# A change to a kernel

A Trainium2 kernel in Tile for eight cores. Each change is traced through the code before it is run; then its result is given, and at the end why.

## The inputs

From the reference program:

~~~python
kernel_name = 'mk_early_fusion_d1_tok_img256_r4_aef951'
~~~

The reference program's inputs, by name, type and shape, before any split over the cores:

~~~text
x: bfloat16 [4, 64, 56, 56]
txt: bfloat16 [4, 77, 64]
L0_tok_W1: bfloat16 [576, 64]
L0_tok_b1: bfloat16 [64]
L0_tok_W2: bfloat16 [64, 576]
L0_tok_b2: bfloat16 [576]
L0_tok_W3: bfloat16 [576, 64]
L0_tok_b3: bfloat16 [64]
L0_attn_W_Q: bfloat16 [64, 64]
L0_attn_W_V: bfloat16 [64, 64]
L0_attn_W_O: bfloat16 [64, 64]
L0_ffn_gate_w: bfloat16 [64, 8]
L0_ffn_gate_b: bfloat16 [8]
L0_ffn_W1: bfloat16 [8, 64, 128]
L0_ffn_b1: bfloat16 [8, 128]
L0_ffn_W2: bfloat16 [8, 128, 64]
L0_ffn_b2: bfloat16 [8, 64]
~~~

## The kernel

This version passes the check below. Parts that the changes do not touch are left out, as marked.

~~~python
import math
import numpy as np
import concourse.bass as bass
from concourse import mybir
from concourse.replica_groups import PhysicalAddress, get_dma_mask_from_physical, logical_to_physical_core_id
F32 = mybir.dt.float32
F16 = mybir.dt.float16
BF16 = mybir.dt.bfloat16
I32 = mybir.dt.int32
ACT = mybir.ActivationFunctionType
ALU = mybir.AluOpType
AX = mybir.AxisListType
ENG = mybir.EngineType
T = 3213
NI = 112
NT = 7
NP = NI + NT
NJ = 14
NC = NP * NJ
BOUNDS = [0, 401, 803, 1204, 1606, 2007, 2409, 2810, 3212, 3213]
W57 = 57
NS_SYNC = 7
C_CN, C_MK, C_MF, C_OH, C_EP, C_IN = 0, 140, 280, 392, 518, 532
C_O126 = 546
C_RSV = C_O126 + NP
C_RB = C_RSV + 126
C_B1 = C_RB + 126
C_BS = C_B1 + NJ
C_BB = C_BS + NJ
C_B2 = C_BB + NJ
C_HM = C_B2 + NJ
C_CT = C_HM + 2
C_END = C_CT + 140
H_TRIG, H_PM, H_IV = 0, 1792, 1792 + 126
H_TRI = H_IV + 19 * NJ
H_END = H_TRI + 128
def input_shard_spec():
    b = ("core_a", "core_b")
    return {"x": (b, None, None, None), "txt": (b, None, None)}
def _tokens(half):
    tok = np.full((NP, NJ), -1, np.int64)
    for p in range(NI):
        tok[p] = 1568 * half + 14 * p + np.arange(NJ)
    if half == 1:
        for p in range(NT):
            tok[NI + p, :11] = 3136 + 11 * p + np.arange(11)
    return tok
# ... lines 48 to 50 left out
        bc = 2**lev
# ... lines 52 to 78 left out
        def put(c, a):
            a = a.reshape(a.shape[0], -1)
            f[: a.shape[0], c : c + a.shape[1]] = a
# ... lines 82 to 133 left out
def _ns_schedule():
    l, cs = 2e-9, []
    for it in range(17):
        if it < 16:
            le = max(l, 0.02)
            a = le + 1.0
            c = 4.0 / (a * a)
            l = min(c * l * (a - l), c * le)
        else:
            a, c = 2.0, 1.0
        cs.append((a, c))
    return cs
def kernel(tc, ins, outs):
# ... lines 147 to 151 left out
    with (
        tc.tile_pool(name="cst", bufs=1) as cst,
        tc.tile_pool(name="wk", bufs=1) as wk,
        tc.tile_pool(name="ch", bufs=2) as ch,
        tc.tile_pool(name="ps2", bufs=2, space=bass.MemoryType.PSUM) as ps2,
        tc.tile_pool(name="ps1", bufs=2, space=bass.MemoryType.PSUM) as ps1,
        tc.tile_pool(name="psy", bufs=2, space=bass.MemoryType.PSUM) as psy,
    ):
        def pbig(name):
            return ps2.tile([128, 2, 512], F32, name=name, tag="big")
        def phalf(name):
            return psy.tile([128, 512], F32, name=name, tag="y")
        def pone(name, dt=F32):
            return ps1.tile([128, 512 if dt == F32 else 1024], dt, name=name, tag="one")
        V, G_, S_ = nc.vector, nc.gpsimd, nc.scalar
        mm = nc.tensor.matmul
        x = ins["x"]
        idf = cst.tile([128, 128], F32, name="idf")
        wq = cst.tile([64, 64], BF16, name="wq")
        sm_x = cst.tile([128, 28, 56], BF16, name="sm_x")
        hm = cst.tile([128, 2], F32, name="hm")
        halo = cst.tile([128, 1, 56], BF16, name="halo")
        w1s = cst.tile([128, 9, 64], BF16, name="w1s")
        w2 = cst.tile([64, 576], BF16, name="w2")
        w3s = cst.tile([128, 9, 64], BF16, name="w3s")
        b1 = cst.tile([64, 1], BF16, name="b1")
        b2r = cst.tile([128, 9], BF16, name="b2r")
        b3 = cst.tile([64, 1], BF16, name="b3")
        txt = cst.tile([77, 64], BF16, name="txt")
        wv = cst.tile([64, 64], BF16, name="wv")
        wo = cst.tile([64, 64], BF16, name="wo")
        ph = cst.tile([128, H_END], F16, name="ph")
        pf = cst.tile([128, C_END], F32, name="pf")
        fw1 = cst.tile([128, 8, 128], BF16, name="fw1")
        fw2 = cst.tile([128, 8, 64], BF16, name="fw2")
        gw = cst.tile([65, 8], BF16, name="gw")
        fb2 = cst.tile([8, 64], BF16, name="fb2")
        b2v = ins["L0_tok_b2"][:].rearrange("(c k) -> c k", k=9)
        xs = x[0, :, bass.ds(half * 28, 28), :]
        xh = x[0, :, bass.ds(28 - half, 1), :]
        def load_pairs(eng, dst, src):
            s = src.rearrange("(c k) o -> c (k o)", k=9)
            eng.dma_start(out=dst[0:64].rearrange("p k o -> p (k o)"), in_=s)
            eng.dma_start(out=dst[64:128, 0:8].rearrange("p k o -> p (k o)"), in_=s[:, 64:576])
        def phl(t, nm):
            return dict(out=t[:], in_=tb[nm][bass.ds(half, 1), :, :].rearrange("a p c -> (a p) c"))
# ... lines 198 to 220 left out
        NB = 1 + 31 * W57
        CH = 7 * W57
        warm = cst.tile([128, 512], BF16, name="warm")
        ones1 = cst.tile([1, 128], F32, name="ones1")
        dum = cst.tile([128, 4], F32, name="dum")
        dbuf = cst.tile([128, NB], BF16, name="dbuf")
        ebuf = cst.tile([128, NB], BF16, name="ebuf")
        idb = cst.tile([128, 128], BF16, name="idb")
        idh = cst.tile([128, 128], F16, name="idh")
        b1f = cst.tile([64, 1], F32, name="b1f")
        b2s = cst.tile([128, 9], F32, name="b2s")
        b3f = cst.tile([64, 1], F32, name="b3f")
        w2p = cst.tile([128, 9, 64], BF16, name="w2p")
        h1s = [cst.tile([128, 2, CH], F16, name=f"h1_{i}") for i in range(2)]
        wqf = cst.tile([64, 64], F32, name="wqf")
        cen = cst.tile([64, 64], F32, name="cen")
        cenh = cst.tile([128, 64], F16, name="cenh")
        i65 = cst.tile([128, 65], F16, name="i65")
        i65b = cst.tile([64, 65], BF16, name="i65b")
        qkw = cst.tile([128, 128], BF16, name="qkw")
        vw = cst.tile([128, 65], F16, name="vw")
        woT = cst.tile([64, 65], BF16, name="woT")
        mv = wk.tile([64, 65], F32, name="mv")
        eps = cst.tile([128, 1], F32, name="eps")
        blk = cst.tile([128, 2], BF16, name="blk")
        o64 = cst.tile([128, 2], BF16, name="o64")
        hT = cst.tile([128, NC + 2], F16, name="hT")
        hTj = hT[:, 0:NC].rearrange("p (j t) -> p j t", t=NP)
        rs_ = wk.tile([64, 1], F32, name="rs_")
        r1 = wk.tile([1, 2], F32, name="r1")
        alpha = wk.tile([64, 1], F32, name="alpha")
        nal = wk.tile([64, 1], F32, name="nal")
        cs = _ns_schedule()
        cas = [wk.tile([64, 1 if i <= NS_SYNC else 2, 64], F32, name=f"caI{i}") for i in range(17)]
        def rows(buf, p0, r0, n, s):
            a = 1 + r0 * W57 - s
            return buf[p0 : p0 + 64, a : a + n * W57].rearrange("p (r c) -> p r c", c=W57)[:, :, :56]
        def caI_src(i):
            return idf[0:64, 0:64].unsqueeze(1).to_broadcast([64, 1 if i <= NS_SYNC else 2, 64])
# ... lines 260 to 263 left out
        tri = ph[0:NP, H_TRI : H_TRI + NP]
        def pfc(c0, w):
            return pf[0:NP, c0 : c0 + NJ * w].rearrange("p (j g) -> p j g", g=w)
        def rsqrt_ops(xin, y, t):
            yi = y.bitcast(I32)
            yield V.tensor_scalar(out=yi, in0=xin.bitcast(I32), scalar1=1, scalar2=None, op0=ALU.logical_shift_right)
            yield V.tensor_scalar(out=yi, in0=yi, scalar1=-1, scalar2=0x5F3759DF, op0=ALU.mult, op1=ALU.add)
            for _ in range(2):
                yield V.tensor_tensor(out=t, in0=y, in1=y, op=ALU.mult)
                yield V.scalar_tensor_tensor(out=t, in0=t, scalar=-0.5, in1=xin, op0=ALU.mult, op1=ALU.mult)
                yield V.scalar_tensor_tensor(out=y, in0=t, scalar=1.5, in1=y, op0=ALU.add, op1=ALU.mult)
        HC = NC // 2
        every_ = [wk.tile([NP, 8, n * 64], BF16, name=f"every{i}") for i, n in enumerate((4, 6, 4))]
        qk = wk.tile([NP, NJ, 2, 64], BF16, name="qk")
        rt = wk.tile([NP, NJ, 2, 2, 64], BF16, name="rt")
        sqh = wk.tile([128, 834], BF16, name="sqh")
        hcc = wk.tile([128, 417], BF16, name="hcc")
        hcs = []
        sqq = wk.tile([128, 4, 417], BF16, name="sqq")
        st = wk.tile([NP, 3 * NJ], F32, name="st")
        rk = wk.tile([NP, 3 * NJ], F32, name="rk")
        rtmp = wk.tile([NP, 3 * NJ], F32, name="rtmp")
        nn = wk.tile([NP, 3 * NJ], F32, name="nn")
        n3 = wk.tile([NP, NJ, 2], F32, name="n3")
        rqk = wk.tile([NP, NJ, 2], F32, name="rqk")
        wi = wk.tile([NP, NJ, 2, 9], BF16, name="wi")
        v = wk.tile([NP, NJ, 65], F16, name="v")
        payload = wk.tile([19, 193], F32, name="payload")
        sgs = wk.tile([9, 2, 2, 64], F32, name="sgs")
        dq = wk.tile([NP, NJ, 64], F32, name="dq")
        dd = wk.tile([NP, NJ], F32, name="dd")
        A = wk.tile([NP, NJ, 10], F32, name="A")
        rsb = wk.tile([NP, 2, 65], F16, name="rsb")
        o16 = wk.tile([126, NP], F16, name="o16")
        rep8 = cst.tile([8, NJ, 8], BF16, name="rep8")
        b2sb = wk.tile([112, 64], F32, name="b2sb")
        b2bd = cst.tile([112, NJ, 64], F16, name="b2bd")
        x2T = wk.tile([128, NC], F16, name="x2T")
        D = wk.tile([NP, NJ, 9], F16, name="D")
        def token_qk(a):
            qq = pbig("qq")
            for k, (ja, n) in enumerate(((a * 7, 4), (a * 7 + 4, 3))):
                for jj in range(n):
                    mm(qq[0:NP, k, jj * 128 : jj * 128 + 128], lhsT=hTj[:, ja + jj, :], rhs=qkw[:], start=True, stop=True, skip_group_check=True)
            for k, (ja, n) in enumerate(((a * 7, 4), (a * 7 + 4, 3))):
                if True:
                    S_.copy(out=qk[:, ja : ja + n].rearrange("p j a c -> p (j a c)"), in_=qq[0:NP, k, 0 : n * 128])
            js = slice(a * 7, a * 7 + 7)
            G_.tensor_tensor(out=rt[:, js, :, 1, 32:64], in0=qk[:, js, :, 0:32], in1=tb4(a, 1, 32, 32), op=ALU.mult)
        def tb4(a, k, lo, n):
            return trig[:, k, a * 7 : a * 7 + 7, lo : lo + n].unsqueeze(2).to_broadcast([NP, 7, 2, n])
        def rt_ops(a):
            js = slice(a * 7, a * 7 + 7)
            yield V.tensor_tensor(out=rt[:, js, :, 0, :], in0=qk[:, js], in1=tb4(a, 0, 0, 64), op=ALU.mult)
            yield V.tensor_tensor(out=rt[:, js, :, 1, 0:32], in0=qk[:, js, :, 32:64], in1=tb4(a, 1, 0, 32), op=ALU.mult)
        def squares(a):
            qp = pbig("qp")
            for k in range(2):
                c0 = (2 * a + k) * 417
                mm(qp[:, k, 0:417], lhsT=qkw[:], rhs=hT[:, c0 : c0 + 417], start=True, stop=True)
            S_.activation(out=sqq[:, 2 * a : 2 * a + 2, :], in_=qp[:, :, 0:417], func=ACT.Square)
        def proj_h():
            for k, c0 in enumerate((0, 417)):
                hcp = phalf("hcp")
                for a in range(2):
                    mm(hcp[64 * a : 64 * a + 64, 0:417], lhsT=cenh[:], rhs=hT[:, a * HC + c0 : a * HC + c0 + 417], start=True, stop=True)
                hcs.append(hcp)
        def square_h():
            V.tensor_copy(hcc[:], hcs[0][:, 0:417])
            V.tensor_tensor(out=sqh[:, 0:417], in0=hcc[:], in1=hcc[:], op=ALU.mult)
            S_.activation(out=sqh[:, 417:834], in_=hcs[1][:, 0:417], func=ACT.Square)
        def proj_v():
            vp = [phalf("vp0"), phalf("vp1")]
            for j in range(NJ):
                mm(vp[j // 7][0:NP, (j % 7) * 65 : (j % 7) * 65 + 65], lhsT=hTj[:, j, :], rhs=vw[:], start=True, stop=True, skip_group_check=True)
            hpt["vp"] = vp
        with tc.manual_schedule(engines={ENG.PE, ENG.Activation, ENG.DVE, ENG.Pool}):
            V.memset(warm[:], 0.0)
            V.memset(ones1[:], 1.0)
            V.memset(dbuf[:, 0:1], 0.0)
            V.memset(dbuf[:, 1711:1712], 0.0)
            V.memset(dbuf[:, 56 : 56 + 30 * W57].rearrange("p (r c) -> p r c", c=W57)[:, :, 0:2], 0.0)
            V.memset(ebuf[:, 0 : 29 * W57].rearrange("p (r c) -> p r c", c=W57)[:, :, 0:3], 0.0)
            S_.activation(out=dum[:, 0:1], in_=warm[:, 0:1], func=ACT.Sigmoid)
            wp = pbig("wp")
            def spin(n, w=256):
                for _ in range(n):
                    mm(wp[:, 0, 0:w], lhsT=warm[:, 0:128], rhs=warm[:, 0:w], start=True, stop=True)
            spin(8)
            m0 = pone("m0")
            mm(m0[0:64, 0:64], lhsT=wq[:], rhs=wq[:], start=True, stop=True)
            spin(4)
            V.tensor_copy(idb[:], idf[:])
            a, c = cs[0]
            V.tensor_scalar(out=cas[0][:], in0=caI_src(0), scalar1=float(c * a), scalar2=None, op0=ALU.mult)
            V.tensor_reduce(out=rs_[:], in_=m0[0:64, 0:64], axis=AX.X, op=ALU.add, apply_absolute_value=True)
            tA = pone("tA", BF16)
            nc.tensor.transpose(m0[0:1, 64:128], rs_[:], idf[0:64, 0:64])
            nc.tensor.transpose(tA[0:64, 0:64], wq[:], idb[0:64, 0:64])
            spin(2)
            V.tensor_reduce(out=r1[:, 0:1], in_=m0[0:1, 64:128], axis=AX.X, op=ALU.max)
            V.reciprocal(r1[:, 1:2], r1[:, 0:1])
            mm(m0[0:64, 128:129], lhsT=ones1[:, 0:64], rhs=r1[:, 1:2], start=True, stop=True)
            spin(6)
            X = wk.tile([64, 64], F32, name="X", tag="X", bufs=2)
            N = wk.tile([64, 2, 64], F32, name="N", tag="N", bufs=2)
            V.tensor_scalar(out=nal[:], in0=m0[0:64, 128:129], scalar1=float(-c), scalar2=None, op0=ALU.mult)
            V.tensor_copy(alpha[:], m0[0:64, 128:129])
            V.scalar_tensor_tensor(out=N[:, 0, :], in0=m0[0:64, 0:64], scalar=nal[:], in1=cas[0][:, 0, :], op0=ALU.mult, op1=ALU.add)
            V.tensor_scalar(out=X[:], in0=tA[0:64, 0:64], scalar1=alpha[:], scalar2=None, op0=ALU.mult)
            for i in range(1, 17):
                a, c = cs[i]
                S_.activation(out=cas[i][:], in_=caI_src(i), func=ACT.Copy, scale=float(c * a))
            S_.copy(out=rows(ebuf, 0, 1, 28, 0), in_=sm_x[0:64])
            for buf, p0, r, s, m in ((dbuf, 0, 0, 0, 0), (ebuf, 0, 0, 0, 0), (dbuf, 64, 0, 1, 0), (dbuf, 0, 29, 0, 1), (dbuf, 64, 29, 1, 1)):
                G_.tensor_scalar(out=rows(buf, p0, r, 1, s), in0=halo[p0 : p0 + 64], scalar1=hm[p0 : p0 + 64, m : m + 1], scalar2=0.0, op0=ALU.mult, op1=ALU.add)
            G_.memset(w2p[64:128], 0.0)
            G_.memset(i65[64:128], 0.0)
            G_.memset(i65[0:64], 1.0 / 64)
            G_.memset(hTj[0:64, :, NI:NP], 0.0)
            G_.memset(hT[0:64, NC : NC + 2], 0.0)
            G_.memset(eps[:], 1e-5)
            G_.memset(blk[:], 0.0)
# ... lines 387 to 415 left out
            def ns_steps():
                nonlocal X, N
                for it in range(17):
                    a, c = cs[it]
                    NT_ = N[:, 0, :] if it <= NS_SYNC else N[:, 1, :]
                    last = it == 16
                    if not last:
                        a2, c2 = cs[it + 1]
                        caI = cas[it + 1]
                    w = 1 if it + 1 <= NS_SYNC else 2
                    Nn = None
                    if not last and it != NS_SYNC:
                        Tt = wk.tile([64, 2, 64], F32, name="Tt", bufs=2)
                        V.scalar_tensor_tensor(out=Tt[:, 0:w], in0=N[:, 0:w], scalar=float(-c2 * a), in1=caI[:, 0:w], op0=ALU.mult, op1=ALU.add)
                        n2 = pone("n2")
                        mm(n2[0:64, 0:64], lhsT=NT_, rhs=N[:, 0, :], start=True, stop=True)
                        if w == 2:
                            mm(n2[0:64, 64:128], lhsT=N[:, 0, :], rhs=NT_, start=True, stop=True)
                        Nn = wk.tile([64, 2, 64], F32, name="N", tag="N", bufs=2)
                        V.scalar_tensor_tensor(
                            out=Nn[:, 0:w].rearrange("p a c -> p (a c)"), in0=n2[0:64, 0 : 64 * w], scalar=float(c2 / c),
                            in1=Tt[:, 0:w].rearrange("p a c -> p (a c)"), op0=ALU.mult, op1=ALU.add,
                        )
                    xp_ = pone("xp_")
                    if last:
                        mm(xp_[0:64, 0:64], lhsT=X[:], rhs=NT_, start=True, stop=True)
                    else:
                        mm(xp_[0:64, 0:64], lhsT=NT_, rhs=X[:], start=True, stop=True)
                    if it == NS_SYNC:
                        mm(xp_[0:64, 64:128], lhsT=X[:], rhs=NT_, start=True, stop=True)
                        XX = wk.tile([64, 2, 64], F32, name="XX")
                        V.tensor_copy(XX[:].rearrange("p a c -> p (a c)"), xp_[0:64, 0:128])
                        yield
                        X = XX[:, 0, :]
                        n2 = pone("n2")
                        mm(n2[0:64, 0:64], lhsT=XX[:, 1, :], rhs=wqf[:], start=True, stop=True)
                        mm(n2[0:64, 64:128], lhsT=wqf[:], rhs=XX[:, 1, :], start=True, stop=True)
                        Nn = wk.tile([64, 2, 64], F32, name="N", tag="N", bufs=2)
                        V.scalar_tensor_tensor(out=Nn[:].rearrange("p a c -> p (a c)"), in0=n2[0:64, 0:128], scalar=float(-c2), in1=caI[:].rearrange("p a c -> p (a c)"), op0=ALU.mult, op1=ALU.add)
                    else:
                        X = wk.tile([64, 64], F32, name="X", tag="X", bufs=2)
                        V.tensor_copy(X[:], xp_[0:64, 0:64])
                    N = Nn
                    yield
                pk = pone("pk")
                mm(pk[0:64, 0:64], lhsT=cen[:], rhs=X[:], start=True, stop=True)
                S_.copy(out=qkw[0:64, 64:128], in_=pk[0:64, 0:64])
                yield
            h1t, hpt, tst, spt = {}, {}, {}, {}
            def spin3(n):
                w3p = pbig("w3p")
                for _ in range(n):
                    mm(w3p[:, 0, 0:256], lhsT=warm[:, 0:128], rhs=warm[:, 0:256], start=True, stop=True)
            def h1_mm(pr, lo, hi):
                if lo == 0:
                    h1t[pr] = [pbig("h1p"), None]
                h1p = h1t[pr][0]
                for q in range(lo, hi):
                    cc, m = q // 5, q % 5
                    buf, off, K, tap = pairs[m]
                    o = off + pr * 2 * CH + cc * CH
                    mm(h1p[0:64, cc, 0:CH], lhsT=w1s[0:K, tap, :], rhs=buf[0:K, o : o + CH], start=(m == 0), stop=(m == 4))
                if hi == 10:
                    h1 = h1s[pr]
                    S_.activation(out=h1[0:64], in_=h1p[0:64, :, 0:CH], func=ACT.Relu, bias=b1f[:])
                    h1t[pr][1] = h1
            def sp_mm(u):
                pr, m = u // 5, u % 5
                K, tap = pairs[m][2:]
                sp = pbig("sp")
                for cc in range(2):
                    mm(sp[0:K, cc, 0:CH], lhsT=w2p[:, tap : tap + K // 64, :].rearrange("p k c -> p (k c)"), rhs=h1t[pr][1][:, cc, :], start=True, stop=True)
                s = ch.tile([128, 2 * CH], F16, name="s", bufs=3)
                S_.activation(out=s[0:K].rearrange("p (a c) -> p a c", a=2), in_=sp[0:K, :, 0:CH], func=ACT.Sigmoid, bias=b2s[0:K, tap : tap + 1])
                spt[u] = s
            def ts_mul(u):
                pr, m = u // 5, u % 5
                buf, off, K, tap = pairs[m]
                n0 = off + pr * 2 * CH
                ts = ch.tile([128, 2 * CH], F16, name="ts", bufs=3)
                V.tensor_tensor(out=ts[0:K], in0=spt[u][0:K], in1=buf[0:K, n0 : n0 + 2 * CH], op=ALU.mult)
                tst[u] = ts
            def w3_mm(u):
                pr, m = u // 5, u % 5
                K, tap = pairs[m][2:]
                if m == 0:
                    hpt[pr] = [phalf("hp0"), phalf("hp1")]
                hp = hpt[pr]
                for cc in range(2):
                    mm(hp[cc][0:64, 0:CH], lhsT=w3s[0:K, tap, :], rhs=tst[u][0:K, cc * CH : (cc + 1) * CH], start=(m == 0), stop=(m == 4))
            def h_out(pr):
                for cc in range(2):
                    q = (pr * 2 + cc) * 28
                    o_ = hTj[0:64, :, q : q + 28].rearrange("p j (r u) -> p r u j", u=4)
                    i_ = hpt[pr][cc][0:64, 0:CH].rearrange("p (r c) -> p r c", c=W57)[:, :, :56].rearrange("p r (u j) -> p r u j", j=NJ)
                    if cc == 0 or pr == 0:
                        S_.activation(out=o_, in_=i_, func=ACT.Identity, bias=b3f[:])
                    else:
                        V.tensor_scalar(out=o_, in0=i_, scalar1=b3f[:], scalar2=None, op0=ALU.add)
# ... lines 515 to 527 left out
            def prep2():
                prep = hpt["prep"]
                mm(prep[0][0:64, 128:193], lhsT=wv[:], rhs=woT[:], start=True, stop=True, skip_group_check=True)
                S_.copy(out=mv[:], in_=prep[0][0:64, 128:193])
            def prep3():
                prep = hpt["prep"]
                mm(prep[0][0:64, 256:321], lhsT=cen[:], rhs=mv[:], start=True, stop=True, skip_group_check=True)
                S_.copy(out=vw[0:64], in_=prep[0][0:64, 256:321])
# ... lines 536 to 540 left out
            def tail_(u):
                w3_mm(u)
                if u % 5 == 4:
                    h_out(u // 5)
            def lead_(u):
                if u + 1 < 10:
                    ts_mul(u + 1)
                if u + 2 < 10:
                    sp_mm(u + 2)
            for u in range(10):
                if u < 9:
                    chunks.append(lambda u=u: lead_(u))
                chunks.append(lambda u=u: tail_(u))
            ns = ns_steps()
            next(ns)
            V.tensor_copy(rows(dbuf, 0, 1, 28, 0), sm_x[0:64])
            V.tensor_copy(rows(dbuf, 64, 1, 28, 1), sm_x[64:128])
            spin(7)
            next(ns)
            V.tensor_copy(rows(ebuf, 64, 1, 28, 55), sm_x[64:128])
            spin(2)
            live, nst = True, 2
            while chunks or live:
                if chunks:
                    chunks.pop(0)()
                if live and nst > NS_SYNC and chunks:
                    chunks.pop(0)()
                if live:
                    live = next(ns, "end") != "end"
                    nst += 1
            spin3(6)
            squares(0)
            squares(1)
            proj_h()
            square_h()
            token_qk(0)
            stp = pone("stp")
            sqf = sqq[:].rearrange("p a c -> p (a c)")
            for j in range(NJ):
                mm(stp[0:NP, 2 * j : 2 * j + 2], lhsT=sqf[:, j * NP : j * NP + NP], rhs=blk[:], start=True, stop=True, skip_group_check=True)
            for jj in range(7):
                mm(stp[0:NP, 2 * NJ + jj : 3 * NJ : 7], lhsT=sqh[:, jj * NP : jj * NP + NP], rhs=o64[:], start=True, stop=True, skip_group_check=True)
            token_qk(1)
            spin3(5)
# ... lines 585 to 639 left out
        slots = wk.tile([19, 8, 193], F32, name="slots")
        groups = [list(range(8))]
        with tc.collective(replica_groups=groups, shared_outs=[slots[:]], sems=1) as cc:
            (recv,) = cc.sems
            cc.remote_dma_broadcast_einops(slots[:], payload[:], remote_sem=recv, repeat="R p f -> S p R f")
            cc.wait_inc(recv, 16, acquire=[slots[:]])
        tots = wk.tile([19, 193], F32, name="tots")
        qrep = wk.tile([64, NJ, 9], F32, name="qrep")
        kT = wk.tile([64, 9], F32, name="kT")
        fbd = wk.tile([126, NJ, 9], F32, name="fbd")
        sbs = wk.tile([126, 2, 65], F32, name="sbs")
        bdm = wk.tile([126, 2, NJ, 65], F16, name="bdm")
        w10 = wk.tile([NP, NJ, 10], F32, name="w10")
        mean = wk.tile([NP, NJ], F32, name="mean")
        dev = wk.tile([NP, NJ, 10], F32, name="dev")
        var = wk.tile([NP, NJ], F32, name="var")
        mx = wk.tile([NP, NJ], F32, name="mx")
        am = wk.tile([NP, NJ, 10], F32, name="am")
        rs = wk.tile([NP, NJ], F32, name="rs")
        rst = wk.tile([NP, NJ], F32, name="rst")
        ee = wk.tile([NP, NJ, 10], F32, name="ee")
        Z = wk.tile([NP, NJ], F32, name="Z")
        pcw = wk.tile([NP, NJ, 9], F32, name="pcw")
        pc = wk.tile([NP, NJ], F32, name="pc")
        p9 = wk.tile([NP, NJ], F32, name="p9")
        dm = wk.tile([NP, NJ, 8], F32, name="dm")
        dTs = wk.tile([126, NP], F16, name="dTs")
        t1 = wk.tile([NP, NJ, 65], F16, name="t1")
        t2 = wk.tile([NP, NJ, 65], F16, name="t2")
        x2 = wk.tile([NP, NJ, 64], F16, name="x2")
        sq = wk.tile([NP, NJ, 64], BF16, name="sq")
        s2 = wk.tile([NP, 3, NJ], F32, name="s2")
        x2h = wk.tile([NP, NJ, 64], F16, name="x2h")
        H2 = [slice(0, 7), slice(7, 14)]
        def yv(a):
            return yp[a][0:NP, 0:455].rearrange("p (j c) -> p j c", c=65)
        def bc(t, js, n):
            return t[:, js].unsqueeze(2).to_broadcast([NP, 7, n])
        region = tc.manual_schedule(engines={ENG.PE, ENG.Activation, ENG.DVE, ENG.Pool})
        with region:
            pmv = slots[:].rearrange("p (b h) f -> p b h f", h=2)[:, bass.ds(pid // 2, 1)]
            V.tensor_tensor(out=tots[:].unsqueeze(1), in0=pmv[:, :, 0, :], in1=pmv[:, :, 1, :], op=ALU.add)
            ftp = pone("ftp")
            nc.tensor.transpose(ftp[0:64, 0:9], tots[0:9, 0:64], idf[0:9, 0:9])
            nc.tensor.transpose(ftp[0:64, 16:25], tots[0:9, 64:128], idf[0:9, 0:9])
            V.tensor_copy(qrep[:], ftp[0:64, 0:9].unsqueeze(1).to_broadcast([64, NJ, 9]))
            S_.copy(out=kT[:], in_=ftp[0:64, 16:25])
            sbp = pone("sbp")
            mm(sbp[0:126, 0:65], lhsT=pf[0:19, C_RSV : C_RSV + 126], rhs=tots[:, 128:193], start=True, stop=True)
            mm(sbp[0:126, 65:130], lhsT=pf[0:19, C_RB : C_RB + 126], rhs=tots[:, 128:193], start=True, stop=True)
            S_.copy(out=sbs[:].rearrange("p a c -> p (a c)"), in_=sbp[0:126, 0:130])
            fr = pone("fr")
            mm(fr[0:126, 0:9], lhsT=qrep[:].rearrange("p j g -> p (j g)"), rhs=kT[:], start=True, stop=True)
            V.tensor_tensor(out=fbd[:], in0=fr[0:126, 0:9].unsqueeze(1).to_broadcast([126, NJ, 9]), in1=pf[0:126, C_B1 : C_B1 + NJ].unsqueeze(2).to_broadcast([126, NJ, 9]), op=ALU.mult)
            ft = pone("ft")
            mm(ft[0:NP, 0:126], lhsT=pf[0:126, C_O126 : C_O126 + NP], rhs=fbd[:].rearrange("p j g -> p (j g)"), start=True, stop=True)
# ... lines 696 to 702 left out
            def spin2(n):
                for _ in range(n):
                    mm(sp2[:, 0:256], lhsT=warm[:, 0:128], rhs=warm[:, 0:256], start=True, stop=True)
# ... lines 706 to 719 left out
            def both(f):
                for js in H2:
                    f(js)
# ... lines 723 to 758 left out
            nc.tensor.transpose(dT[0:126, 0:NP], D[:].rearrange("p j g -> p (j g)"), idh[0:NP, 0:NP])
            S_.copy(out=dTs[:], in_=dT[0:126, 0:NP])
            for a, js in enumerate(H2):
                V.tensor_tensor(out=t1[:, js], in0=Pp[0:NP, a, 0:455].rearrange("p (j c) -> p j c", c=65), in1=bc(pc, js, 65), op=ALU.mult)
            for a, js in enumerate(H2):
                for l, rr_ in ((dTs, bdm[:, 0, js]), (idh[0:NP, 0:NP], t1[:, js]), (idh[0:NP, 0:NP], t2[:, js])):
                    mm(yp[a][0:NP, 0:455], lhsT=l[:] if l is dTs else l, rhs=rr_.rearrange("p j c -> p (j c)"), start=False, stop=rr_ is None, skip_group_check=True)
            G_.tensor_tensor(
                out=b2bd[:], in0=b2sb[:].unsqueeze(1).to_broadcast([112, NJ, 64]),
                in1=pf[0:112, C_B2 : C_B2 + NJ].unsqueeze(2).to_broadcast([112, NJ, 64]), op=ALU.mult,
            )
            mt = wk.tile([NP, NJ], F32, name="mt")
            for a, js in enumerate(H2):
                V.tensor_copy(mt[:, js], yv(a)[:, :, 64])
                V.tensor_tensor(out=x2[:, js], in0=yv(a)[:, :, 0:64], in1=bc(mt, js, 64), op=ALU.subtract)
                S_.activation(out=sq[:, js], in_=x2[:, js], func=ACT.Square, scale=0.125)
            for js in H2:
                V.tensor_reduce(out=s2[:, 0, js], in_=sq[:, js], axis=AX.X, op=ALU.add)
                S_.activation(out=s2[:, 1, js], in_=s2[:, 0, js], func=ACT.Sqrt, bias=eps[0:NP])
            S_.activation(out=dum[0:NP, 3:4], in_=s2[:, 1, 13:14], func=ACT.Gelu)
            spin2(24)
            xps = []
            for a, js in enumerate(H2):
                V.reciprocal(s2[:, 2, js], s2[:, 1, js])
                V.tensor_tensor(out=x2h[:, js], in0=x2[:, js], in1=s2[:, 2, js].unsqueeze(2).to_broadcast([NP, 7, 64]), op=ALU.mult)
                xp = pone("xp", F16)
                for jj in range(7):
                    nc.tensor.transpose(xp[0:64, jj * 120 : jj * 120 + NP], x2h[:, a * 7 + jj, :], idh[0:NP, 0:NP])
                dst = x2T[0:64, a * 833 : a * 833 + 833].rearrange("p (j t) -> p j t", t=NP)
                src = xp[0:64, 0:840].rearrange("p (j t) -> p j t", t=120)[:, :, 0:NP]
                if a == 0:
                    S_.copy(out=dst, in_=src)
                else:
                    V.tensor_copy(dst, src)
        def bc8(t):
            return t.unsqueeze(2).to_broadcast([NP, NJ, 8])
        g0 = wk.tile([NP, NJ, 8], F32, name="g0")
        gm = wk.tile([NP, NJ], F32, name="gm")
        th = wk.tile([NP, NJ, 8], F32, name="th")
        g1 = wk.tile([NP, NJ, 8], F32, name="g1")
        ge = wk.tile([NP, NJ, 8], F32, name="ge")
        gz = wk.tile([NP, NJ], F32, name="gz")
        cw = wk.tile([NP, NJ, 8], F32, name="cw")
        cwh = wk.tile([NP, NJ, 8], F16, name="cwh")
        cwT = wk.tile([112, NP], F16, name="cwT")
        grp = [(0, 3), (3, 4), (7, 4), (11, 3)]
        GT = [wk.tile([128, 8, nj * NP], F16, name=f"G{i}") for i, (_, nj) in enumerate(grp)]
        osb = wk.tile([NP, NJ, 64], BF16, name="osb")
        sy = wk.tile([NP, NJ, 8, 64], F16, name="sy")
        sy4 = wk.tile([NP, NJ, 4, 64], F16, name="sy4")
        sy2 = wk.tile([NP, 10, 2, 64], F16, name="sy2")
        def up_gelu(gi, e2):
            j0, nj = grp[gi]
            n = nj * NP
            up = pbig("up")
            for k in range(2):
                mm(up[:, k, 0:n], lhsT=fw1[:, 2 * e2 + k, :], rhs=x2T[:, j0 * NP : j0 * NP + n], start=True, stop=True)
            S_.activation(out=GT[gi][:, 2 * e2 : 2 * e2 + 2, :], in_=up[:, :, 0:n], func=ACT.Gelu)
        def down(j):
            gi = max(i for i in range(4) if grp[i][0] <= j)
            jj = j - grp[gi][0]
            yy = pone("yy")
            for e in range(8):
                mm(yy[0:NP, e * 64 : e * 64 + 64], lhsT=GT[gi][:, e, jj * NP : (jj + 1) * NP], rhs=fw2[:, e, :], start=True, stop=True, skip_group_check=True)
            V.tensor_tensor(out=sy[:, j], in0=yy[0:NP].rearrange("p (e c) -> p e c", c=64), in1=cw[:, j, :].unsqueeze(2).to_broadcast([NP, 8, 64]), op=ALU.mult)
            if j < 11:
                V.tensor_tensor(out=sy4[:, j], in0=sy[:, j, 0:4], in1=sy[:, j, 4:8], op=ALU.add)
            if j < 10:
                G_.tensor_tensor(out=sy2[:, j], in0=sy4[:, j, 0:2], in1=sy4[:, j, 2:4], op=ALU.add)
        def red(j0, nj, copy=True):
            a, jo = j0 // 7, j0 % 7
            dst = yv(a)[:, jo : jo + nj, 0:64]
            mm(dst, lhsT=cwT[:], rhs=b2bd[:, j0 : j0 + nj, :], start=False, stop=False, skip_group_check=True)
            part, ne = (sy2, 2) if j0 < 10 else (sy4, 4) if j0 < 11 else (sy, 8)
            for e in range(ne):
                mm(dst, lhsT=idh[0:NP, 0:NP], rhs=part[:, j0 : j0 + nj, e, :], start=False, stop=(e == ne - 1), skip_group_check=True)
            if copy:
                V.tensor_copy(osb[:, j0 : j0 + nj], dst)
        def send(i, j0, j1):
            every, recv = every_[i], cc.sems[i]
            src = osb[:, j0:j1].rearrange("p j c -> p (j c)")
            for arm in tc.SwitchCoreId([ENG.Pool]):
                r = arm.logical % 8
                here = [
                    PhysicalAddress.from_phys(logical_to_physical_core_id(arm.logical - r + k, arm.node_id_4), node_id=arm.node_id_4)
                    for k in range(8)
                ]
                masks = [get_dma_mask_from_physical(pa.phys, here[0].phys) for pa in here]
                cc.remote_dma(every[:, r], src, remote_sem=recv, pid=here[0].pnc, routing_id=here[0].rid, dma_engine_mask=masks[r])
                if r == 0:
                    cc.wait_inc(recv, sum(m.bit_count() for m in masks), acquire=[every[:]])
            ev = every[:].rearrange("p (b h) f -> p b h f", h=2)
            for hf in range(2):
                o = out[:, 1568 * hf : 1568 * hf + 1568, :].rearrange("b (p j) c -> p b (j c)", j=NJ)
                eng = nc.sync if hf or i == 0 else nc.scalar
                eng.dma_start(out=o[:, :, j0 * 64 : j1 * 64], in_=ev[0:NI, :, hf, :])
            o = out[:, 3136:3213, :].rearrange("b (p j) c -> p b (j c)", j=11)
            n = (min(j1, 11) - j0) * 64
            if n > 0:
                nc.sync.dma_start(out=o[:, :, j0 * 64 : j0 * 64 + n], in_=ev[NI:NP, :, 1, 0:n])
        def spin5(n):
            w5 = pbig("w5")
            for _ in range(n):
                mm(w5[:, 0, 0:256], lhsT=warm[:, 0:128], rhs=warm[:, 0:256], start=True, stop=True)
        def gate():
            lgs = [pone("lg0"), pone("lg1")]
            for j in range(NJ):
                mm(lgs[j // 7][0:NP, (j % 7) * 8 : (j % 7) * 8 + 8], lhsT=x2T[0:65, j * NP : j * NP + NP], rhs=gw[:], start=True, stop=True, skip_group_check=True)
            def h8(t, j):
                return t[:, j].unsqueeze(2).to_broadcast([NP, 7, 8])
            def two(f):
                for k, j in enumerate(H2):
                    f(j, lgs[k][0:NP, 0:56].rearrange("p (j e) -> p j e", e=8))
            tt = V.tensor_tensor
            two(lambda j, l: V.tensor_reduce(out=gm[:, j], in_=l, axis=AX.X, op=ALU.max))
            two(lambda j, l: tt(out=g0[:, j], in0=l, in1=h8(gm, j), op=ALU.subtract))
            two(lambda j, l: S_.activation(out=th[:, j], in_=g0[:, j], func=ACT.Tanh, scale=0.5))
            two(lambda j, l: V.tensor_scalar(out=g1[:, j], in0=g0[:, j], scalar1=0.0, scalar2=-1e30, op0=ALU.is_ge, op1=ALU.mult))
            two(lambda j, l: V.tensor_scalar(out=ge[:, j], in0=th[:, j], scalar1=-1.0, scalar2=1.0, op0=ALU.mult, op1=ALU.add))
            two(lambda j, l: tt(out=g1[:, j], in0=g1[:, j], in1=g0[:, j], op=ALU.add))
            V.reciprocal(ge[:, H2[0]], ge[:, H2[0]])
            two(lambda j, l: V.tensor_reduce(out=gm[:, j], in_=g1[:, j], axis=AX.X, op=ALU.max))
            V.scalar_tensor_tensor(out=ge[:, H2[0]], in0=th[:, H2[0]], scalar=1.0, in1=ge[:, H2[0]], op0=ALU.add, op1=ALU.mult)
            two(lambda j, l: tt(out=g1[:, j], in0=g0[:, j], in1=h8(gm, j), op=ALU.is_ge))
            V.tensor_reduce(out=gz[:, H2[0]], in_=ge[:, H2[0]], axis=AX.X, op=ALU.add)
            tt(out=g1[:, H2[0]], in0=g1[:, H2[0]], in1=ge[:, H2[0]], op=ALU.mult)
            V.reciprocal(gz[:, H2[0]], gz[:, H2[0]])
            tt(out=cw[:, H2[0]], in0=g1[:, H2[0]], in1=h8(gz, H2[0]), op=ALU.mult)
        def gate_rest():
            j, tt = H2[1], V.tensor_tensor
            V.reciprocal(ge[:, j], ge[:, j])
            V.scalar_tensor_tensor(out=ge[:, j], in0=th[:, j], scalar=1.0, in1=ge[:, j], op0=ALU.add, op1=ALU.mult)
            V.tensor_reduce(out=gz[:, j], in_=ge[:, j], axis=AX.X, op=ALU.add)
            tt(out=g1[:, j], in0=g1[:, j], in1=ge[:, j], op=ALU.mult)
            V.reciprocal(gz[:, j], gz[:, j])
            tt(out=cw[:, j], in0=g1[:, j], in1=gz[:, j].unsqueeze(2).to_broadcast([NP, 7, 8]), op=ALU.mult)
            G_.tensor_copy(cwh[:], cw[:])
        def gate_T():
            cwTp = pone("cwTp", F16)
            nc.tensor.transpose(cwTp[0:112, 0:NP], cwh[:].rearrange("p j e -> p (j e)"), idh[0:NP, 0:NP])
            V.tensor_copy(cwT[:], cwTp[0:112, 0:NP])
        with tc.collective(replica_groups=groups, shared_outs=[t[:] for t in every_], sems=3) as cc:
            with tc.manual_schedule(engines={ENG.PE, ENG.Activation, ENG.DVE}):
                def spin4(n):
                    w4 = pone("w4")
                    for _ in range(n):
                        mm(w4[:, 0:256], lhsT=warm[:, 0:128], rhs=warm[:, 0:256], start=True, stop=True)
                gate()
                gate_rest()
                up_gelu(0, 0)
                up_gelu(0, 1)
                spin4(6)
                up_gelu(0, 2)
                spin4(2)
                up_gelu(0, 3)
                spin4(2)
                up_gelu(1, 0)
                up_gelu(1, 1)
                down(0)
                up_gelu(1, 2)
                down(1)
                up_gelu(1, 3)
                down(2)
                gate_T()
                up_gelu(2, 0)
                down(3)
                up_gelu(2, 1)
                down(4)
                up_gelu(2, 2)
                red(0, 4)
            send(0, 0, 4)
            with tc.manual_schedule(engines={ENG.PE, ENG.Activation, ENG.DVE}):
                down(5)
                up_gelu(2, 3)
                down(6)
                up_gelu(3, 0)
                down(7)
                up_gelu(3, 1)
                red(4, 3)
                down(8)
                up_gelu(3, 2)
                down(9)
                up_gelu(3, 3)
                down(10)
                spin5(2)
                red(7, 3)
            send(1, 4, 10)
            with tc.manual_schedule(engines={ENG.PE, ENG.Activation, ENG.DVE}):
                down(11)
                spin5(2)
                down(12)
                red(10, 1, False)
                spin5(2)
                down(13)
                spin5(2)
                red(11, 2, False)
                red(13, 1, False)
                V.tensor_copy(osb[:, 10:14], yv(1)[:, 3:7, 0:64])
            send(2, 10, 14)
~~~

## The check

Each version is built for the chip and then run in the instruction-level simulator with its race detector on. The run must end, and the outputs must be finite and agree with the reference within bounds. A version can fail by a data race, a semaphore race, a deadlock, NaN or inf, wrong values, a read of memory that it has not written, or a refusal by the build. The simulator fills memory that was never written with NaN and refuses most reads of bytes that still belong to an earlier tile. Tile gives a tile its slot at its first write; tiles of one tag take their slots in the order in which the code first writes them, while other ready work may be reordered; a deadlock over slots is found when the kernel is built.

## Change 1, to the kernel above

~~~diff
--- before.py
+++ after.py
@@ -277,8 +277,6 @@
         qk = wk.tile([NP, NJ, 2, 64], BF16, name="qk")
         rt = wk.tile([NP, NJ, 2, 2, 64], BF16, name="rt")
         sqh = wk.tile([128, 834], BF16, name="sqh")
-        hcc = wk.tile([128, 417], BF16, name="hcc")
-        hcs = []
         sqq = wk.tile([128, 4, 417], BF16, name="sqq")
         st = wk.tile([NP, 3 * NJ], F32, name="st")
         rk = wk.tile([NP, 3 * NJ], F32, name="rk")
@@ -322,16 +320,14 @@
                 c0 = (2 * a + k) * 417
                 mm(qp[:, k, 0:417], lhsT=qkw[:], rhs=hT[:, c0 : c0 + 417], start=True, stop=True)
             S_.activation(out=sqq[:, 2 * a : 2 * a + 2, :], in_=qp[:, :, 0:417], func=ACT.Square)
-        def proj_h():
-            for k, c0 in enumerate((0, 417)):
-                hcp = phalf("hcp")
-                for a in range(2):
-                    mm(hcp[64 * a : 64 * a + 64, 0:417], lhsT=cenh[:], rhs=hT[:, a * HC + c0 : a * HC + c0 + 417], start=True, stop=True)
-                hcs.append(hcp)
-        def square_h():
-            V.tensor_copy(hcc[:], hcs[0][:, 0:417])
-            V.tensor_tensor(out=sqh[:, 0:417], in0=hcc[:], in1=hcc[:], op=ALU.mult)
-            S_.activation(out=sqh[:, 417:834], in_=hcs[1][:, 0:417], func=ACT.Square)
+        def square_h(k):
+            c0 = k * 417
+            hcp = phalf("hcp")
+            for a in range(2):
+                mm(hcp[64 * a : 64 * a + 64, 0:417], lhsT=cenh[:], rhs=hT[:, a * HC + c0 : a * HC + c0 + 417], start=True, stop=True)
+            hcc = wk.tile([128, 417], BF16, name=f"hcc{k}")
+            V.tensor_copy(hcc[:], hcp[:, 0:417])
+            V.tensor_tensor(out=sqh[:, c0 : c0 + 417], in0=hcc[:], in1=hcc[:], op=ALU.mult)
         def proj_v():
             vp = [phalf("vp0"), phalf("vp1")]
             for j in range(NJ):
@@ -360,11 +356,11 @@
             tA = pone("tA", BF16)
             nc.tensor.transpose(m0[0:1, 64:128], rs_[:], idf[0:64, 0:64])
             nc.tensor.transpose(tA[0:64, 0:64], wq[:], idb[0:64, 0:64])
-            spin(2)
+            spin(3)
             V.tensor_reduce(out=r1[:, 0:1], in_=m0[0:1, 64:128], axis=AX.X, op=ALU.max)
             V.reciprocal(r1[:, 1:2], r1[:, 0:1])
             mm(m0[0:64, 128:129], lhsT=ones1[:, 0:64], rhs=r1[:, 1:2], start=True, stop=True)
-            spin(6)
+            spin(4)
             X = wk.tile([64, 64], F32, name="X", tag="X", bufs=2)
             N = wk.tile([64, 2, 64], F32, name="N", tag="N", bufs=2)
             V.tensor_scalar(out=nal[:], in0=m0[0:64, 128:129], scalar1=float(-c), scalar2=None, op0=ALU.mult)
@@ -373,9 +369,10 @@
             V.tensor_scalar(out=X[:], in0=tA[0:64, 0:64], scalar1=alpha[:], scalar2=None, op0=ALU.mult)
             for i in range(1, 17):
                 a, c = cs[i]
+                if i == 9:
+                    S_.copy(out=rows(ebuf, 0, 1, 28, 0), in_=sm_x[0:64])
                 S_.activation(out=cas[i][:], in_=caI_src(i), func=ACT.Copy, scale=float(c * a))
-            S_.copy(out=rows(ebuf, 0, 1, 28, 0), in_=sm_x[0:64])
-            for buf, p0, r, s, m in ((dbuf, 0, 0, 0, 0), (ebuf, 0, 0, 0, 0), (dbuf, 64, 0, 1, 0), (dbuf, 0, 29, 0, 1), (dbuf, 64, 29, 1, 1)):
+            for buf, p0, r, s, m in ((dbuf, 0, 0, 0, 0), (dbuf, 64, 0, 1, 0), (ebuf, 0, 0, 0, 0), (dbuf, 0, 29, 0, 1), (dbuf, 64, 29, 1, 1)):
                 G_.tensor_scalar(out=rows(buf, p0, r, 1, s), in0=halo[p0 : p0 + 64], scalar1=hm[p0 : p0 + 64, m : m + 1], scalar2=0.0, op0=ALU.mult, op1=ALU.add)
             G_.memset(w2p[64:128], 0.0)
             G_.memset(i65[64:128], 0.0)
@@ -471,10 +468,11 @@
                     h1t[pr] = [pbig("h1p"), None]
                 h1p = h1t[pr][0]
                 for q in range(lo, hi):
-                    cc, m = q // 5, q % 5
+                    cc, i = q // 5, q % 5
+                    m = (0, 2, 3, 4, 1)[i]
                     buf, off, K, tap = pairs[m]
                     o = off + pr * 2 * CH + cc * CH
-                    mm(h1p[0:64, cc, 0:CH], lhsT=w1s[0:K, tap, :], rhs=buf[0:K, o : o + CH], start=(m == 0), stop=(m == 4))
+                    mm(h1p[0:64, cc, 0:CH], lhsT=w1s[0:K, tap, :], rhs=buf[0:K, o : o + CH], start=(i == 0), stop=(i == 4))
                 if hi == 10:
                     h1 = h1s[pr]
                     S_.activation(out=h1[0:64], in_=h1p[0:64, :, 0:CH], func=ACT.Relu, bias=b1f[:])
@@ -552,14 +550,15 @@
                     chunks.append(lambda u=u: lead_(u))
                 chunks.append(lambda u=u: tail_(u))
             ns = ns_steps()
+            V.tensor_copy(rows(dbuf, 0, 1, 28, 0), sm_x[0:64])
             next(ns)
-            V.tensor_copy(rows(dbuf, 0, 1, 28, 0), sm_x[0:64])
             V.tensor_copy(rows(dbuf, 64, 1, 28, 1), sm_x[64:128])
-            spin(7)
-            next(ns)
+            spin(8)
+            chunks.pop(0)()
             V.tensor_copy(rows(ebuf, 64, 1, 28, 55), sm_x[64:128])
-            spin(2)
-            live, nst = True, 2
+            live, nst = True, 1
+            live = next(ns, "end") != "end"
+            nst += 1
             while chunks or live:
                 if chunks:
                     chunks.pop(0)()
@@ -569,10 +568,10 @@
                     live = next(ns, "end") != "end"
                     nst += 1
             spin3(6)
+            square_h(0)
             squares(0)
+            square_h(1)
             squares(1)
-            proj_h()
-            square_h()
             token_qk(0)
             stp = pone("stp")
             sqf = sqq[:].rearrange("p a c -> p (a c)")
@@ -682,8 +681,8 @@
             ftp = pone("ftp")
             nc.tensor.transpose(ftp[0:64, 0:9], tots[0:9, 0:64], idf[0:9, 0:9])
             nc.tensor.transpose(ftp[0:64, 16:25], tots[0:9, 64:128], idf[0:9, 0:9])
+            V.tensor_copy(kT[:], ftp[0:64, 16:25])
             V.tensor_copy(qrep[:], ftp[0:64, 0:9].unsqueeze(1).to_broadcast([64, NJ, 9]))
-            S_.copy(out=kT[:], in_=ftp[0:64, 16:25])
             sbp = pone("sbp")
             mm(sbp[0:126, 0:65], lhsT=pf[0:19, C_RSV : C_RSV + 126], rhs=tots[:, 128:193], start=True, stop=True)
             mm(sbp[0:126, 65:130], lhsT=pf[0:19, C_RB : C_RB + 126], rhs=tots[:, 128:193], start=True, stop=True)
@@ -767,10 +766,9 @@
                 out=b2bd[:], in0=b2sb[:].unsqueeze(1).to_broadcast([112, NJ, 64]),
                 in1=pf[0:112, C_B2 : C_B2 + NJ].unsqueeze(2).to_broadcast([112, NJ, 64]), op=ALU.mult,
             )
-            mt = wk.tile([NP, NJ], F32, name="mt")
+            rsh = wk.tile([NP, NJ], F16, name="rsh")
             for a, js in enumerate(H2):
-                V.tensor_copy(mt[:, js], yv(a)[:, :, 64])
-                V.tensor_tensor(out=x2[:, js], in0=yv(a)[:, :, 0:64], in1=bc(mt, js, 64), op=ALU.subtract)
+                V.tensor_tensor(out=x2[:, js], in0=yv(a)[:, :, 0:64], in1=yv(a)[:, :, 64:65].to_broadcast([NP, 7, 64]), op=ALU.subtract)
                 S_.activation(out=sq[:, js], in_=x2[:, js], func=ACT.Square, scale=0.125)
             for js in H2:
                 V.tensor_reduce(out=s2[:, 0, js], in_=sq[:, js], axis=AX.X, op=ALU.add)
@@ -780,16 +778,16 @@
             xps = []
             for a, js in enumerate(H2):
                 V.reciprocal(s2[:, 2, js], s2[:, 1, js])
-                V.tensor_tensor(out=x2h[:, js], in0=x2[:, js], in1=s2[:, 2, js].unsqueeze(2).to_broadcast([NP, 7, 64]), op=ALU.mult)
+                V.tensor_copy(rsh[:, js], s2[:, 2, js])
+                V.tensor_tensor(out=x2h[:, js], in0=x2[:, js], in1=rsh[:, js].unsqueeze(2).to_broadcast([NP, 7, 64]), op=ALU.mult)
                 xp = pone("xp", F16)
                 for jj in range(7):
                     nc.tensor.transpose(xp[0:64, jj * 120 : jj * 120 + NP], x2h[:, a * 7 + jj, :], idh[0:NP, 0:NP])
                 dst = x2T[0:64, a * 833 : a * 833 + 833].rearrange("p (j t) -> p j t", t=NP)
                 src = xp[0:64, 0:840].rearrange("p (j t) -> p j t", t=120)[:, :, 0:NP]
-                if a == 0:
-                    S_.copy(out=dst, in_=src)
-                else:
-                    V.tensor_copy(dst, src)
+                xps.append((dst, src))
+            for dst, src in xps:
+                V.tensor_copy(dst, src)
         def bc8(t):
             return t.unsqueeze(2).to_broadcast([NP, NJ, 8])
         g0 = wk.tile([NP, NJ, 8], F32, name="g0")
@@ -807,13 +805,19 @@
         sy = wk.tile([NP, NJ, 8, 64], F16, name="sy")
         sy4 = wk.tile([NP, NJ, 4, 64], F16, name="sy4")
         sy2 = wk.tile([NP, 10, 2, 64], F16, name="sy2")
-        def up_gelu(gi, e2):
+        upt = {}
+        def up_mm(gi, e2):
             j0, nj = grp[gi]
             n = nj * NP
-            up = pbig("up")
+            up = upt[gi, e2] = pbig("up")
             for k in range(2):
                 mm(up[:, k, 0:n], lhsT=fw1[:, 2 * e2 + k, :], rhs=x2T[:, j0 * NP : j0 * NP + n], start=True, stop=True)
-            S_.activation(out=GT[gi][:, 2 * e2 : 2 * e2 + 2, :], in_=up[:, :, 0:n], func=ACT.Gelu)
+        def up_act(gi, e2):
+            n = grp[gi][1] * NP
+            S_.activation(out=GT[gi][:, 2 * e2 : 2 * e2 + 2, :], in_=upt[gi, e2][:, :, 0:n], func=ACT.Gelu)
+        def up_gelu(gi, e2):
+            up_mm(gi, e2)
+            up_act(gi, e2)
         def down(j):
             gi = max(i for i in range(4) if grp[i][0] <= j)
             jj = j - grp[gi][0]
@@ -828,7 +832,6 @@
         def red(j0, nj, copy=True):
             a, jo = j0 // 7, j0 % 7
             dst = yv(a)[:, jo : jo + nj, 0:64]
-            mm(dst, lhsT=cwT[:], rhs=b2bd[:, j0 : j0 + nj, :], start=False, stop=False, skip_group_check=True)
             part, ne = (sy2, 2) if j0 < 10 else (sy4, 4) if j0 < 11 else (sy, 8)
             for e in range(ne):
                 mm(dst, lhsT=idh[0:NP, 0:NP], rhs=part[:, j0 : j0 + nj, e, :], start=False, stop=(e == ne - 1), skip_group_check=True)
@@ -862,8 +865,11 @@
                 mm(w5[:, 0, 0:256], lhsT=warm[:, 0:128], rhs=warm[:, 0:256], start=True, stop=True)
         def gate():
             lgs = [pone("lg0"), pone("lg1")]
-            for j in range(NJ):
-                mm(lgs[j // 7][0:NP, (j % 7) * 8 : (j % 7) * 8 + 8], lhsT=x2T[0:65, j * NP : j * NP + NP], rhs=gw[:], start=True, stop=True, skip_group_check=True)
+            for k in range(2):
+                for j in range(7 * k, 7 * k + 7):
+                    mm(lgs[k][0:NP, (j % 7) * 8 : (j % 7) * 8 + 8], lhsT=x2T[0:65, j * NP : j * NP + NP], rhs=gw[:], start=True, stop=True, skip_group_check=True)
+                if k == 0:
+                    up_mm(0, 0)
             def h8(t, j):
                 return t[:, j].unsqueeze(2).to_broadcast([NP, 7, 8])
             def two(f):
@@ -872,6 +878,7 @@
             tt = V.tensor_tensor
             two(lambda j, l: V.tensor_reduce(out=gm[:, j], in_=l, axis=AX.X, op=ALU.max))
             two(lambda j, l: tt(out=g0[:, j], in0=l, in1=h8(gm, j), op=ALU.subtract))
+            up_act(0, 0)
             two(lambda j, l: S_.activation(out=th[:, j], in_=g0[:, j], func=ACT.Tanh, scale=0.5))
             two(lambda j, l: V.tensor_scalar(out=g1[:, j], in0=g0[:, j], scalar1=0.0, scalar2=-1e30, op0=ALU.is_ge, op1=ALU.mult))
             two(lambda j, l: V.tensor_scalar(out=ge[:, j], in0=th[:, j], scalar1=-1.0, scalar2=1.0, op0=ALU.mult, op1=ALU.add))
@@ -897,6 +904,9 @@
             cwTp = pone("cwTp", F16)
             nc.tensor.transpose(cwTp[0:112, 0:NP], cwh[:].rearrange("p j e -> p (j e)"), idh[0:NP, 0:NP])
             V.tensor_copy(cwT[:], cwTp[0:112, 0:NP])
+        def bias2():
+            for a, js in enumerate(H2):
+                mm(yv(a)[:, :, 0:64], lhsT=cwT[:], rhs=b2bd[:, js, :], start=False, stop=False, skip_group_check=True)
         with tc.collective(replica_groups=groups, shared_outs=[t[:] for t in every_], sems=3) as cc:
             with tc.manual_schedule(engines={ENG.PE, ENG.Activation, ENG.DVE}):
                 def spin4(n):
@@ -905,7 +915,6 @@
                         mm(w4[:, 0:256], lhsT=warm[:, 0:128], rhs=warm[:, 0:256], start=True, stop=True)
                 gate()
                 gate_rest()
-                up_gelu(0, 0)
                 up_gelu(0, 1)
                 spin4(6)
                 up_gelu(0, 2)
@@ -913,10 +922,10 @@
                 up_gelu(0, 3)
                 spin4(2)
                 up_gelu(1, 0)
+                down(0)
                 up_gelu(1, 1)
-                down(0)
+                down(1)
                 up_gelu(1, 2)
-                down(1)
                 up_gelu(1, 3)
                 down(2)
                 gate_T()
@@ -925,6 +934,7 @@
                 up_gelu(2, 1)
                 down(4)
                 up_gelu(2, 2)
+                bias2()
                 red(0, 4)
             send(0, 0, 4)
             with tc.manual_schedule(engines={ENG.PE, ENG.Activation, ENG.DVE}):
@@ -947,10 +957,10 @@
                 down(11)
                 spin5(2)
                 down(12)
-                red(10, 1, False)
                 spin5(2)
                 down(13)
                 spin5(2)
+                red(10, 1, False)
                 red(11, 2, False)
                 red(13, 1, False)
                 V.tensor_copy(osb[:, 10:14], yv(1)[:, 3:7, 0:64])
~~~

### Trace

1. The diff, hunk by hunk.
 - `hcc`, `hcs` and `proj_h` go. `square_h(k)` takes one `phalf` tile (tag "y"), `hcc0`/`hcc1` in `wk`, and half of `sqh`.
 - Counts of `spin` change; these write only `wp`.
 - The ACT copy into `ebuf` rows 0:64 moves before `cas[9]`; two GpSimd halo writes swap.
 - `h1_mm` visits the pairs as 0,2,3,4,1.
 - The `dbuf` copy moves before the first `next(ns)`; one chunk is popped before the upper `ebuf` copy.
 - `kT` is copied on VectorE.
 - `mt` goes: `x2` takes `yv(a)` twice. `rsh` (F16) is new.
 - Both `xp` copies go to VectorE, after both transposes.
 - `up_gelu` splits into `up_mm` and `up_act`; `gate` interleaves them.
 - The bias matmul leaves `red` and becomes `bias2()`.
 - `down` and `red(10,1)` change position.

2. `square_h`. k=0 writes `hcp[0:64, 0:417]` and `hcp[64:128, 0:417]` from `hT` columns 0..416 and 833..1249; k=1 uses 417..833 and 1250..1666. NC = 119*14 = 1666 and `hT` has 1668 columns, so the last read is in range. `hcc{k}` is written by `V.tensor_copy` before the multiply, and `sqh` receives 0..416 and 417..833, all 834 columns. The multiply reads two SBUF operands, with one PSUM operand in the copy before it. Every part is written before the `stp` matmuls read it. `hcp` is released by its copy, so two "y" slots are enough.

3. Do the `ebuf` move and halo swap leave a reader early? The five halo writes cover the same five rows, and the ACT copy covers rows 1..28 of the lower half. All are issued before any chunk. The order between engines follows from tracked dependencies, so nothing here is unordered.

4. Does the chunk popped early read upper `ebuf` before `V.tensor_copy(rows(ebuf, 64, 1, 28, 55), ...)`? The shift of 55 is W57 - 2, which joins tap 2 to tap 3, so `ebuf` appears to serve pair 1 alone. The new order puts pair 1 at i=4, so q=0..3 use pairs 0,2,3,4. With a first chunk of `h1_mm(0, 0, 4)` nothing of `ebuf` would be read; with hi=5, it would. The `pairs` list and the first chunks are left out, so this stays unresolved. The flags are right: `start=(i == 0)`, `stop=(i == 4)` for each cc.

5. The loop's counters: `nst` is 1, one `next(ns)` makes it 2, as before. `wp` and `h1p` can hold the two "big" slots; `wp` sees no write after `spin(8)`, so the next "big" tile can have its slot. Nothing circular.

6. `kT`: `ftp[0:64, 16:25]` is one PSUM operand on VectorE with SBUF output, written by the second transpose above it. Legal.

7. The `x2` line now reads `V.tensor_tensor(out=x2[:, js], in0=yv(a)[:, :, 0:64], in1=yv(a)[:, :, 64:65].to_broadcast([NP, 7, 64]), op=ALU.subtract)`. Where do both inputs live? `yv(a)` is `yp[a][0:NP, 0:455]`, and the matmuls `mm(yp[a][0:NP, 0:455], ...)` write it, so it is PSUM. Shapes agree: [119, 7, 64] against [119, 7, 1] broadcast. Could `in1` count as a pointer scalar? No: it is a tensor operand with seven distinct values per partition, and the instruction is `tensor_tensor`. The Trainium skill's PSUM page states that a VectorE instruction may take at most one tensor input from PSUM, and that a second is read as zeros with no error on the chip; only pointer scalars and two match pairs are exempt. The removed `V.tensor_copy(mt[:, js], yv(a)[:, :, 64])` brought the mean into SBUF for exactly this subtraction. The rule is broken for a=0 and again for a=1, whatever the schedule.

8. What would follow if the instruction were accepted as the chip treats it? `x2` would hold y without its mean removed. `sq`, the variance and `x2h` would all be taken from that, then `gate`'s logits and every `up_mm`. The result would be finite and wrong. If the builder enforces the operand rule, the kernel is refused before any value exists.

9. `rsh`: `V.tensor_copy(rsh[:, js], s2[:, 2, js])` follows the reciprocal and precedes its use, half by half. `x2h` is F16 already; rounding the scale to F16 costs about 2^-11. Two SBUF inputs both start at partition 0, the same quadrant. `xp` is allocated twice before either copy, which takes both "one" slots. No other "one" tile is first written between them, and the copies come before `lg0`, so this closes.

10. `gate`: PE order is seven lg0 matmuls, `up_mm(0, 0)`, seven lg1 matmuls. `up` is tag "big" and reads `x2T` columns 0..356, within the first 833 that the first copy filled (rows 64 up are set in left-out lines, unchanged). `up_act(0, 0)` precedes Tanh on ACT and depends only on `up_mm`. `lg0` and `lg1` hold the two "one" slots until `g0`, and `up` needs neither. No cycle.

11. `bias2`: output [119, 7, 64] is 448 columns at a stride of 65 per token, inside one bank; `rhs` is `b2bd[:, js, :]`, [112, 7, 64]. `cwT` comes from `gate_T` earlier. Each token gets its bias once, as before, before `red(0, 4)`. `start=False` clears no bits, so the residual stays. All `x2` reads of `yp` lie earlier in the code.

12. `down(0)` after `up_gelu(1, 0)` has all of `GT[0]` and `cw` (written through `gate_rest`). `red(10, 1)` later reads `sy4[:, 10]`, written in `down(10)`. Both close.

13. Ranking. The certain fault is step 7: two PSUM tensor inputs in one VectorE instruction, met at build if that rule is checked, otherwise as wrong values by step 8. The unseen chunk list in step 4 is only a possibility. The forecast is a refusal by the build on an operand combination the hardware does not allow, with wrong values as the next likeliest ending.

Verdict before the run: the build refuses it (chance of passing: 17 in 100).

### Result

The version was refused by the build.

~~~text
AssertionError: tensor_tensor: in0 and in1 cannot both be in PSUM; an instruction reads at most one non-scalar input from PSUM (copy one to SBUF first)
~~~

## Trying a fix

Step 7 found this fault. The assertion names `in0` and `in1` of a `tensor_tensor`: these are `yv(a)[:, :, 0:64]` and `yv(a)[:, :, 64:65]`, both views of the PSUM tile `yp[a]`. A repair can bring the mean into SBUF first, as `mt` did.

~~~diff
--- before.py
+++ after.py
@@ -767,7 +767,9 @@
                 in1=pf[0:112, C_B2 : C_B2 + NJ].unsqueeze(2).to_broadcast([112, NJ, 64]), op=ALU.mult,
             )
+            mt = wk.tile([NP, NJ], F32, name="mt")
             rsh = wk.tile([NP, NJ], F16, name="rsh")
             for a, js in enumerate(H2):
-                V.tensor_tensor(out=x2[:, js], in0=yv(a)[:, :, 0:64], in1=yv(a)[:, :, 64:65].to_broadcast([NP, 7, 64]), op=ALU.subtract)
+                V.tensor_copy(mt[:, js], yv(a)[:, :, 64])
+                V.tensor_tensor(out=x2[:, js], in0=yv(a)[:, :, 0:64], in1=bc(mt, js, 64), op=ALU.subtract)
                 S_.activation(out=sq[:, js], in_=x2[:, js], func=ACT.Square, scale=0.125)
             for js in H2:
~~~

The subtraction then has one PSUM input and one SBUF input, the form that passed before. `mt` holds 56 bytes per partition beside `rsh` and the two `hcc` tiles, of which one is new. The main remaining risk is a second fault that the refusal hid: the early chunk may read upper `ebuf` before its copy, or the slots of tag "one" or "big" may deadlock. The F16 `rsh` adds a small rounding. Chance of passing: 77 in 100.

The patched version passed the check.

The run confirms that the two restored `mt` lines and the SBUF operand are enough for the check; the patched version was not run on a chip. The patch cures the fault and gives up the direct PSUM read of the mean, one VectorE copy per half. The other hunks, with `rsh`, `bias2` and the early chunk, passed together, but none was tested alone. The printed lines show no second place to mend.

## Why change 1 failed

One VectorE instruction takes at most one non-scalar tensor input from PSUM. The rule comes from the PSUM page of the Trainium skill and is asserted by the builder. A broadcast view passed as `in1` of a `tensor_tensor` stays a tensor input. Before the change `mt`, an SBUF tile, protected these lines: its copy read PSUM once, and the subtraction read PSUM once. No timing or slot is involved.

On a chip. The build refuses this version, so no program exists and nothing reaches a chip.

The trace in hindsight. The forecast was right, and step 7 decided it. Step 4 left open what `pairs` and the first chunks hold, as those lines are left out; step 5 rested on the assumption that no left-out line calls `spin`, and step 10 on left-out lines for rows 64 up of `x2T`. The patched version differs from the failing one only in the `mt` lines, so it keeps the early `chunks.pop(0)()`, the `ebuf` order and the split `up_mm`, and the check accepts them. The possible fault of step 4 is therefore not one that this check finds.

To carry over. When a change drops a PSUM-to-SBUF copy that feeds a VectorE instruction with two tensor inputs, such as `tensor_tensor`, check where both inputs now live: two tensor inputs from PSUM are refused, even if one is a broadcast of a few columns of the same tile.
